# A change to a kernel

A Trainium2 kernel in Tile for eight cores. Each change is traced through the code before it is run; then its result is given, and at the end why.

## The inputs

From the reference program:

~~~python
kernel_name = 'mk_audio_tower_d1_tok_audfeat512_r4_32d3b5'
~~~

The reference program's inputs, by name, type and shape, before any split over the cores:

~~~text
x: bfloat16 [128, 256, 128]
L0_tok_W: bfloat16 [1, 128]
L0_tok_b: bfloat16 [1]
L0_attn_W_Q: bfloat16 [128, 128]
L0_attn_W_K: bfloat16 [128, 128]
L0_attn_W_V: bfloat16 [128, 128]
L0_attn_W_G: bfloat16 [128, 128]
L0_attn_W_O: bfloat16 [128, 128]
L0_attn_gn_weight: bfloat16 [128]
L0_attn_gn_bias: bfloat16 [128]
L0_ffn_Wg: bfloat16 [128, 8]
L0_ffn_W1: bfloat16 [8, 128, 512]
L0_ffn_b1: bfloat16 [8, 512]
L0_ffn_W2: bfloat16 [8, 512, 128]
L0_ffn_b2: bfloat16 [8, 128]
L0_ffn_ln_g: bfloat16 [128]
L0_ffn_ln_b: bfloat16 [128]
L0_ffn_out_g: bfloat16 [128]
L0_ffn_out_b: bfloat16 [128]
~~~

## The kernel

This version passes the check below.

~~~python
import heapq
import numpy as np
import ml_dtypes
from concourse import mybir
BF = mybir.dt.bfloat16
F32 = mybir.dt.float32
U32 = mybir.dt.uint32
I32 = mybir.dt.int32
ACT = mybir.ActivationFunctionType
OP = mybir.AluOpType
EPS = 1e-5
G = 2
NB = 16
NBG = NB // G
TG = 512 // G
TI = TG // 128
NBLK = 2 * NBG
NEARLY = 3
PREP = 0.75
def input_shard_spec():
    return {"x": (("core_a", "core_b", "hbm"), None, None)}
def _consts():
    p = np.arange(128)
    ident = np.eye(128, dtype=np.float32)
    g16 = np.where((p[:, None] // 16) == np.arange(8)[None, :], 1.0 / 16, 0.0)
    gam = 1.0 - np.exp2(-5.0 - np.arange(8))
    t = np.arange(32)
    d = t[None, :] - t[:, None]
    decay = np.stack([np.where(d >= 0, np.exp(d * np.log(gm)), 0.0) * 0.25 for gm in gam], axis=1)
    decay = np.tile(decay.reshape(32, 256), (4, 1))
    dmask = np.zeros((128, NBLK), np.float32)
    rowoff = np.zeros((128, 1), np.float32)
    for i in range(NBLK):
        r = 32 * (i % 4) + i // 4
        dmask[r, i] = 1.0
        rowoff[r] = 128.0 * (i % 2)
    c1 = np.concatenate([ident, dmask, g16], axis=1).astype(ml_dtypes.bfloat16)
    bmask = ((p[:, None] // 32) % 2 == np.arange(2)[None, :]).astype(np.float32)
    iot = np.stack([2.0 * p, 2.0 * p + 1], axis=1)
    e8 = np.tile(np.arange(8)[None, :], (128, 1))
    cf = np.concatenate([iot, rowoff, np.full((128, 1), EPS), e8, np.full((128, 16), -0.5),
                         np.full((128, 4), 0.5), bmask], axis=1).astype(np.float32)
    return c1, cf, decay.astype(np.float32)
def kernel(tc, ins, outs):
    nc = tc.nc
    V, S, P, T, Y = nc.vector, nc.scalar, nc.gpsimd, nc.tensor, nc.sync
    x, out = ins["x"], outs[0]
    c1n, cfn, dcn = _consts()
    c1d = nc.inline_tensor(c1n, name="c1d")
    dcd = nc.inline_tensor(dcn, name="dcd")
    cfd = nc.inline_tensor(cfn, name="cfd")
    with tc.sbuf_pool(name="w", bufs=1) as wp, tc.sbuf_pool(name="s", bufs=1) as sp, \
            tc.psum_pool(name="pf", bufs=2) as pf, tc.psum_pool(name="pb", bufs=1) as pb, \
            tc.psum_pool(name="po", bufs=2) as po:
        def single(g, shape, dt, name):
            if g == 0:
                return po.tile(shape, dt, name=name, tag="op")
            return pf.tile(shape, dt, name=name, tag="f")
        def double(k, shape, dt, name):
            return pb.tile(shape, dt, name=name, tag=f"h{k % 2}")
        xs = wp.tile([128, NB, 2, 128], BF, name="xs")
        c1 = wp.tile([128, c1n.shape[1]], BF, name="c1")
        decay = wp.tile([128, 8, 32], F32, name="decay")
        cf = wp.tile([128, cfn.shape[1]], F32, name="cf")
        wz = wp.tile([128, 63], BF, name="wz")
        onesb = wp.tile([128, 128], BF, name="onesb")
        wkqg = wp.tile([128, 5, 128], BF, name="wkqg")
        wvi = wp.tile([128, 2, 128], BF, name="wvi")
        vz = [wp.tile([128, TI, 2, 4, 64], BF, name=f"vz{g}") for g in range(G)]
        onesrow = wp.tile([1, 512], BF, name="onesrow")
        o128 = wp.tile([1, 128], BF, name="o128")
        V.memset(wz[:], 0.0)
        V.memset(onesb[:], 1.0)
        V.memset(wkqg[:, 0:4, :], 0.0)
        for g in range(G):
            V.memset(vz[g][:], 0.0)
        V.memset(onesrow[:], 1.0)
        V.memset(o128[:], 1.0 / 128)
        vec = wp.tile([128, 4], BF, name="vec")
        col = lambda n: ins[n].rearrange("(d o) -> d o", o=1)
        S.dma_start(out=c1[:], in_=c1d[:, :])
        S.dma_start(out=wz[:, 31:32], in_=ins["L0_tok_W"].rearrange("o d -> d o"))
        S.dma_start(out=cf[:], in_=cfd[:, :])
        S.preload_act_table(ACT.Gelu_apprx_tanh)
        wqkvg = wp.tile([128, 4, 128], BF, name="wqkvg")
        w1 = wp.tile([128, 8, 512], BF, name="w1")
        for q in range(4):
            Y.dma_start(out=xs[:, 4 * q:4 * q + 4, :, :].rearrange("p b r d -> p b (r d)"),
                        in_=x[4 * q:4 * q + 4].rearrange("b (p r) d -> p b (r d)", r=2))
            if q == 1:
                for i, n in enumerate(["W_K", "W_Q", "W_V", "W_G"]):
                    Y.dma_start(out=wqkvg[:, i, :], in_=ins["L0_attn_" + n][:, :])
        for i, n in enumerate(["L0_ffn_ln_g", "L0_ffn_ln_b", "L0_attn_gn_weight"]):
            P.dma_start(out=vec[:, i:i + 1], in_=col(n))
        b1 = wp.tile([1, 4096], BF, name="b1")
        P.dma_start(out=b1[:], in_=ins["L0_ffn_b1"].rearrange("(o e) h -> o (e h)", o=1))
        P.dma_start(out=decay[:].rearrange("p h t -> p (h t)"), in_=dcd[:, :])
        gnb = wp.tile([1, 128], BF, name="gnb")
        P.dma_start(out=gnb[:], in_=ins["L0_attn_gn_bias"].rearrange("(o d) -> o d", o=1))
        wg = wp.tile([128, 8], BF, name="wg")
        P.dma_start(out=wg[:], in_=ins["L0_ffn_Wg"][:, :])
        b2 = wp.tile([8, 128], BF, name="b2")
        P.dma_start(out=b2[:], in_=ins["L0_ffn_b2"][:, :])
        for q in range(2):
            Y.dma_start(out=w1[:, 4 * q:4 * q + 4, :], in_=ins["L0_ffn_W1"][4 * q:4 * q + 4].rearrange("e d h -> d e h"))
        wo0 = wp.tile([128, 128], BF, name="wo0")
        Y.dma_start(out=wo0[:], in_=ins["L0_attn_W_O"][:, :])
        ogb = wp.tile([128, 2, 128], BF, name="ogb")
        Y.dma_start(out=ogb[:, 0, :], in_=ins["L0_ffn_out_g"].rearrange("(o d) -> o d", o=1).broadcast_to([128, 128]))
        Y.dma_start(out=ogb[:, 1, :], in_=ins["L0_ffn_out_b"].rearrange("(o d) -> o d", o=1).broadcast_to([128, 128]))
        w2 = wp.tile([128, 8, 4, 128], BF, name="w2")
        for q in range(2):
            Y.dma_start(out=w2[:, 4 * q:4 * q + 4].rearrange("p e c d -> p e (c d)"),
                        in_=ins["L0_ffn_W2"][4 * q:4 * q + 4].rearrange("e (p c) d -> p e (c d)", c=4))
        identb, dmask, g16 = c1[:, 0:128], c1[:, 128:128 + NBLK], c1[:, 128 + NBLK:136 + NBLK]
        iot, rowoff, epsc, e8, mh, ph, bmask = (cf[:, 0:2], cf[:, 2:3], cf[:, 3:4], cf[:, 4:12], cf[:, 12:28], cf[:, 28:32],
                                                cf[:, 32:34])
        identf = wp.tile([128, 128], F32, name="identf")
        jcb = wp.tile([128, 128], BF, name="jcb")
        vecf = wp.tile([128, 4], F32, name="vecf")
        mm = wp.tile([128, 128], BF, name="mm")
        lnb128 = wp.tile([128, 1], F32, name="lnb128")
        wgf = wp.tile([128, 8], F32, name="wgf")
        wo = wp.tile([128, 128], BF, name="wo")
        w1p = wp.tile([128, 8, 512], BF, name="w1p")
        lng, lnb, gnw = (vecf[:, i:i + 1] for i in range(3))
        st = [dict() for _ in range(G)]
        def prep_a():
            V.tensor_scalar(out=jcb[:], in0=identb, scalar1=-1.0 / 128, scalar2=None, op0=OP.add)
            P.tensor_copy(out=wvi[:, 1, :], in_=identb)
            P.tensor_copy(out=identf[:], in_=identb)
            P.tensor_copy(out=vecf[:, 0:3], in_=vec[:, 0:3])
            P.tensor_scalar(out=lnb128[:], in0=lnb, scalar1=1.0 / 128, scalar2=None, op0=OP.mult)
            P.tensor_scalar(out=mm[:], in0=jcb[:], scalar1=lng, scalar2=lnb128[:], op0=OP.mult, op1=OP.add)
            P.tensor_copy(out=wgf[:], in_=wg[:])
            P.tensor_scalar(out=wo[:], in0=wo0[:], scalar1=0.5, scalar2=None, op0=OP.mult)
        def centre():
            ps = pf.tile([128, 4, 128], F32, name="wps", tag="f")
            T.matmul(ps[:].rearrange("p a b -> p (a b)"), lhsT=jcb[:], rhs=wqkvg[:].rearrange("p a b -> p (a b)"), start=True, stop=True)
            yield 0.7
            vs = wp.tile([128, 8], F32, name="vs")
            vc = wp.tile([128, 128], F32, name="vc")
            S.copy(out=vc[:], in_=ps[:, 2, :])
            yield 0.3
            V.tensor_reduce(out=vs[:], in_=vc[:].rearrange("p (h k) -> p h k", k=16), axis=mybir.AxisListType.X, op=OP.add)
            yield 0.3
            pr = lambda a: a.rearrange("p (h e k) -> p h e k", e=2, k=16)
            for e in range(2):
                S.copy(out=pr(wkqg[:, e, :])[:, :, e, :], in_=pr(ps[:, 0, :])[:, :, e, :])
            pr2 = lambda a: a.rearrange("p (g r k) -> p g r k", r=2, k=32)
            for r in range(2):
                S.copy(out=pr2(wkqg[:, 2 + r, :])[:, :, r, :], in_=pr2(ps[:, 1, :])[:, :, r, :])
            V.scalar_tensor_tensor(out=wvi[:, 0, :].rearrange("p (h k) -> p h k", k=16),
                                   in0=vs[:].unsqueeze(2).broadcast_to([128, 8, 16]), scalar=-1.0 / 16,
                                   in1=vc[:].rearrange("p (h k) -> p h k", k=16), op0=OP.mult, op1=OP.add)
            yield 0.6
            S.copy(out=wkqg[:, 4, :], in_=ps[:, 3, :])
        def prep_w1(k, es):
            ps = double(k, [128, 2, 512], F32, "w1ps")
            for e in es:
                T.matmul(ps[:, e % 2], lhsT=mm[:], rhs=w1[:, e, :], start=True, stop=False)
                T.matmul(ps[:, e % 2], lhsT=o128[:], rhs=b1[:, 512 * e:512 * e + 512], start=False, stop=True)
                S.copy(out=w1p[:, e, :], in_=ps[:, e % 2])
                yield PREP
        def front(g):
            t, b0, s = str(g), g * NBG, st[g]
            sb = lambda shape, dt, name: sp.tile(shape, dt, name=name + t)
            xT = sb([128, NBG, 2, 128], BF, "xT")
            sc = single(g, [128, 128], F32, "sc")
            tp = []
            for q in range(2):
                tp.append(double(q, [128, 2, 1024], BF, "tp"))
                for bl in range(4):
                    for r in range(2):
                        c = (bl % 2 * 2 + r) * 128
                        T.transpose(tp[q][:, bl // 2, c:c + 128], xs[:, b0 + 4 * q + bl, r, :], identb)
                if q == 0:
                    yield 1.0
                dst = xT[:, 4 * q:4 * q + 4].rearrange("p b r t -> p (b r t)")
                if g == 0:
                    V.tensor_copy(out=dst[:, 0:512], in_=tp[q][:, 0, 0:512])
                else:
                    S.copy(out=dst[:, 0:512], in_=tp[q][:, 0, 0:512])
                S.copy(out=dst[:, 512:1024], in_=tp[q][:, 1, 0:512])
            yield 1.0
            for i in range(NBLK):
                bl, half = i // 2, i % 2
                j, k = i % 4, i // 4
                T.matmul(sc[32 * j:32 * j + 32, :].rearrange("p (t r) -> p r t", r=2), lhsT=wz[:, 31 - k:63 - k],
                         rhs=xT[:, bl, :, 64 * half:64 * half + 64],
                         start=(k == 0), stop=(k == NBLK // 4 - 1), tile_position=(0, 32 * j))
                if i == 7:
                    yield 0.8
            yield 0.5
            m = sb([128, 2, 8], F32, "m")
            idx = sb([128, 2, 8], U32, "idx")
            mr = sb([128, 128], F32, "mr")
            V.max(out=m[:, 0, :], in_=sc[:])
            yield 0.33
            V.match_replace(out=mr[:], in_to_replace=m[:, 0, :], in_values=sc[:], imm_value=-3.0e38)
            yield 0.2
            V.max_index(out=idx[:, 0, :], in_max=m[:, 0, :], in_values=sc[:])
            V.max(out=m[:, 1, :], in_=mr[:])
            yield 0.53
            V.max_index(out=idx[:, 1, :], in_max=m[:, 1, :], in_values=mr[:])
            yield 0.33
            ir = sb([128, NBLK, 16], BF, "ir")
            V.scalar_tensor_tensor(out=ir[:], in0=idx[:].rearrange("p a b -> p (a b)").unsqueeze(1).broadcast_to([128, NBLK, 16]),
                                   scalar=rowoff, in1=dmask.unsqueeze(2).broadcast_to([128, NBLK, 16]), op0=OP.add, op1=OP.mult)
            yield 0.55
            ib = single(g, [128, NBLK * 16], F32, "ib")
            T.matmul(ib[:], lhsT=onesb[:], rhs=ir[:].rearrange("p i j -> p (i j)"), start=True, stop=True)
            yield 0.4
            ibs = sb([128, NBLK * 16], BF, "ibs")
            S.copy(out=ibs[:], in_=ib[:])
            yield 0.42
            oh = sb([128, 2, NBG, 32], BF, "oh")
            for r in range(2):
                V.tensor_scalar(out=oh[:, r].rearrange("p b j -> p (b j)"), in0=ibs[:], scalar1=iot[:, r:r + 1], scalar2=None, op0=OP.is_equal)
            yield 0.55
            hp = single(g, [128, TG], F32, "hp")
            for b in range(NBG):
                for r in range(2):
                    T.matmul(hp[:, 32 * b:32 * b + 32], lhsT=xs[:, b0 + b, r, :], rhs=oh[:, r, b, :], start=(r == 0), stop=(r == 1))
            yield 0.65
            hT = sb([128, TG], BF, "hT")
            S.copy(out=hT[:], in_=hp[:])
            yield 0.45
            hv = []
            for i in range(TI):
                hv.append(single(g, [128, 2, 128], F32, f"hv{i}"))
                T.matmul(hv[i][:].rearrange("p a b -> p (a b)"), lhsT=hT[:, 128 * i:128 * i + 128],
                         rhs=wvi[:].rearrange("p a b -> p (a b)"), start=True, stop=True)
            kq = double(g, [128, 4, TG], F32, "kq")
            for i in (2, 3, 0, 1):
                T.matmul(kq[:, i, :], lhsT=wkqg[:, i, :], rhs=hT[:], start=True, stop=True)
            yield 0.45
            s6 = sb([128, TI, 6], F32, "s6a")
            mv = sb([128, TI, 2], F32, "mva")
            for i in range(TI):
                V.bn_stats(out=s6[:, i, :], in_=hv[i][:, 1, :])
            yield 0.4
            for i in range(TI):
                V.bn_aggr(out=mv[:, i, :], in_=s6[:, i, :])
            kE = sb([128, 2, TG], BF, "kE")
            qT = sb([128, 2, TG], BF, "qT")
            S.copy(out=qT[:], in_=kq[:, 2:4, :])
            S.copy(out=kE[:], in_=kq[:, 0:2, :])
            yield 0.3
            ve = sb([128, TI], F32, "ve")
            r2 = sb([128, TI], F32, "r2")
            rs = sb([128, TI], F32, "rs")
            er = sb([128, TI], F32, "er")
            r2m = sb([128, TI, 2], F32, "r2m")
            V.tensor_scalar(out=ve[:], in0=mv[:, :, 1], scalar1=EPS, scalar2=None, op0=OP.add)
            yield 0.2
            P.tensor_tensor(out=rs[:], in0=ve[:], in1=mh[:, 0:TI], op=OP.pow)
            P.tensor_scalar(out=er[:], in0=ve[:], scalar1=EPS, scalar2=None, op0=OP.mult)
            V.reciprocal(out=r2[:], in_=ve[:])
            yield 0.2
            V.tensor_tensor(out=r2m[:], in0=r2[:].unsqueeze(2).broadcast_to([128, TI, 2]), in1=bmask.unsqueeze(1).broadcast_to([128, TI, 2]), op=OP.mult)
            yield 0.2
            for i in range(TI):
                src = hv[i][:, 0, :].rearrange("p (h e k) -> p h e k", e=2, k=16)
                dst = [vz[g][:, i, r].rearrange("p h (x k) -> p h x k", k=16)[:, :, ::3, :] for r in range(2)]
                for r in range(2):
                    if i == 0:
                        V.tensor_scalar(out=dst[r], in0=src, scalar1=r2m[:, i, r:r + 1], scalar2=None, op0=OP.mult)
                    else:
                        S.activation(out=dst[r], in_=src, func=ACT.Copy, scale=r2m[:, i, r:r + 1])
            pm = sb([128, 2, TI, 2, 2, 32], BF, "pm")
            s_ = double(g, [128, 2, 512], F32, "s_")
            for i in range(TI):
                for r in range(2):
                    for e in range(2):
                        for bl in range(4):
                            for gg in range(2):
                                b, c = 4 * i + bl, 32 * (4 * i + 2 * r + e)
                                T.matmul(s_[32 * bl:32 * bl + 32, gg, c:c + 32], lhsT=kE[64 * gg:64 * gg + 64, e, 32 * b:32 * b + 32],
                                         rhs=qT[64 * gg:64 * gg + 64, r, 32 * b:32 * b + 32], start=True, stop=True,
                                         tile_position=(64 * gg, 32 * bl))
            yield 0.6
            for i in range(TI):
                V.tensor_tensor(out=pm[:, :, i].rearrange("p g r e t -> p g (r e t)"), in0=s_[:, :, 128 * i:128 * i + 128],
                                in1=decay[:].rearrange("p (g h) t -> p g (h t)", g=2), op=OP.mult)
            xa = sb([128, TI, 128], BF, "xa")
            for i in range(TI):
                S.activation(out=xa[:, i, :], in_=hv[i][:, 1, :], func=ACT.Copy, scale=rs[:, i:i + 1])
            yield 0.85
            rp = double(g, [128, 2, 512], F32, "rp")
            for i in range(TI):
                for bp in range(2):
                    for e in range(2):
                        for hp_ in range(4):
                            for g2 in range(2):
                                c = 32 * (2 * i + bp)
                                T.matmul(rp[32 * hp_:32 * hp_ + 32, g2, c:c + 32], lhsT=vz[g][64 * g2:64 * g2 + 64, i, bp, hp_, 32 * e:32 * e + 32],
                                         rhs=pm[64 * g2:64 * g2 + 64, hp_ // 2, i, hp_ % 2, e, :], start=(e == 0), stop=(e == 1),
                                         tile_position=(64 * g2, 32 * hp_))
            R = single(g, [128, TG], BF, "R")
            for i in range(TI):
                T.transpose(R[:, 128 * i:128 * i + 128], xa[:, i, :], identb)
            yield 0.55
            rpv = rp[:, :, 0:128].rearrange("p g (i x) -> p i g x", i=TI)
            shp = lambda a: a.rearrange("p (i g x) -> p i g x", i=TI, g=2)
            sq = sb([128, TG], BF, "sq")
            S.activation(out=shp(sq[:]), in_=rpv, func=ACT.Square)
            yield 0.45
            rgb = single(g, [128, 512], F32, "rgb")
            vr = rgb[:, TG:TG + TI * 8].rearrange("p (i h) -> p i h", i=TI)
            for i in range(TI):
                T.matmul(vr[:, i, :], lhsT=sq[:, 128 * i:128 * i + 128], rhs=g16, start=True, stop=True)
            xaT = sb([128, TG], BF, "xaT")
            S.copy(out=xaT[:], in_=R[:])
            yield 0.35
            vre = sb([128, TI, 8], F32, "vre")
            rgt = sb([128, TI, 8], F32, "rgt")
            ta = sb([128, TI, 8], F32, "ta")
            rc = sb([128, TG], F32, "rc")
            V.tensor_tensor(out=vre[:], in0=vr, in1=er[:].unsqueeze(2).broadcast_to([128, TI, 8]), op=OP.add)
            yield 0.2
            V.tensor_scalar(out=rgt[:].bitcast(I32), in0=vre[:].bitcast(I32), scalar1=-0.5, scalar2=1597463007.0, op0=OP.mult, op1=OP.add)
            gp = single(g, [128, TG], F32, "gp")
            T.matmul(gp[:], lhsT=wkqg[:, 4, :], rhs=xaT[:], start=True, stop=False)
            T.matmul(gp[:], lhsT=gnb[:], rhs=onesrow[:, :TG], start=False, stop=False)
            yield 0.2
            for k in range(2):
                V.tensor_tensor(out=ta[:], in0=rgt[:], in1=rgt[:], op=OP.mult)
                yield 0.21
                V.scalar_tensor_tensor(out=ta[:], in0=ta[:], scalar=-0.5, in1=vre[:], op0=OP.mult, op1=OP.mult)
                yield 0.21
                V.scalar_tensor_tensor(out=rgt[:], in0=ta[:], scalar=1.5, in1=rgt[:], op0=OP.add, op1=OP.mult)
                yield 0.21
            rgx = sb([128, TI, 8, 16], BF, "rgx")
            V.tensor_copy(out=rgx[:], in_=rgt[:].unsqueeze(3).broadcast_to([128, TI, 8, 16]))
            V.tensor_scalar(out=shp(rc[:]), in0=rpv, scalar1=gnw, scalar2=None, op0=OP.mult)
            yield 0.35
            for i in range(TI):
                T.matmul(rgb[:, 128 * i:128 * i + 128], lhsT=rgx[:, i].rearrange("p h k -> p (h k)"), rhs=identb, start=True, stop=True)
            yield 0.4
            nrm = sb([128, TG], BF, "nrm")
            V.tensor_tensor(out=nrm[:], in0=rgb[:, 0:TG], in1=rc[:], op=OP.mult)
            s["free"] = True
            yield 0.5
            T.matmul(gp[:], lhsT=identb, rhs=nrm[:], start=False, stop=True)
            yield 0.4
            th = sb([128, TG], F32, "th")
            S.activation(out=th[:], in_=gp[:], func=ACT.Tanh, scale=0.5)
            yield 0.42
            sil = sb([128, TG], BF, "sil")
            V.scalar_tensor_tensor(out=sil[:], in0=th[:], scalar=1.0, in1=gp[:], op0=OP.add, op1=OP.mult)
            h2 = single(g, [128, TI, 128], F32, "h2")
            yield 0.5
            for i in range(TI):
                T.matmul(h2[:, i, :], lhsT=sil[:, i::TI], rhs=wo[:], start=True, stop=False)
                T.matmul(h2[:, i, :], lhsT=hT[:, i::TI], rhs=identb, start=False, stop=True)
            yield 0.6
            s6 = sb([128, TI, 6], F32, "s6b")
            mv2 = sb([128, TI, 2], F32, "mvb")
            for i in range(TI):
                V.bn_stats(out=s6[:, i, :], in_=h2[:, i, :])
            yield 0.4
            for i in range(TI):
                V.bn_aggr(out=mv2[:, i, :], in_=s6[:, i, :])
            yield 0.3
            v2 = sb([128, TI], F32, "v2")
            rz = sb([128, TI], F32, "rz")
            q = sb([128, TI], F32, "q")
            rho = sb([128, TI], F32, "rho")
            V.tensor_scalar(out=v2[:], in0=mv2[:, :, 1], scalar1=1.0 + EPS, scalar2=EPS * EPS, op0=OP.mult, op1=OP.add)
            yield 0.2
            P.tensor_tensor(out=rz[:], in0=v2[:], in1=mh[:, 0:TI], op=OP.pow)
            V.tensor_scalar(out=q[:], in0=mv2[:, :, 1], scalar1=EPS, scalar2=None, op0=OP.add)
            h2b = sb([128, TI, 128], F32, "h2b")
            V.tensor_tensor(out=h2b[:], in0=h2[:], in1=ogb[:, 1, :].unsqueeze(1).broadcast_to([128, TI, 128]), op=OP.add)
            V.reciprocal(out=q[:], in_=q[:])
            yield 0.9
            z = sb([128, TI, 128], F32, "z")
            zp = single(g, [128, TG], F32, "zp")
            for i in range(TI):
                V.tensor_scalar(out=z[:, i, :], in0=h2[:, i, :], scalar1=mv2[:, i, 0:1], scalar2=rz[:, i:i + 1], op0=OP.subtract, op1=OP.mult)
                yield 0.35
                T.transpose(zp[:, 128 * i:128 * i + 128], z[:, i, :], identf)
            yield 0.5
            zT = sb([128, TG], BF, "zT")
            S.activation(out=zT[:], in_=zp[:], func=ACT.Copy, bias=1.0)
            s["zT"] = zT
            yield 0.3
            xnT = sb([128, TG], F32, "xnT")
            V.tensor_scalar(out=xnT[:], in0=zp[:], scalar1=lng, scalar2=lnb, op0=OP.mult, op1=OP.add)
            V.tensor_tensor(out=q[:], in0=q[:], in1=v2[:], op=OP.mult)
            P.tensor_tensor(out=rho[:], in0=q[:], in1=ph[:, 0:TI], op=OP.pow)
            acc = sb([128, TI, 128], F32, "acc")
            for i in range(TI):
                P.tensor_scalar(out=acc[:, i, :], in0=z[:, i, :], scalar1=rho[:, i:i + 1], scalar2=None, op0=OP.mult)
            yield 0.6
            lp = single(g, [128, TI, 8], F32, "lp")
            for i in range(TI):
                T.matmul(lp[:, i, :], lhsT=xnT[:, 128 * i:128 * i + 128], rhs=wgf[:], start=True, stop=True)
            yield 0.6
            lg = sb([128, TI, 8], F32, "lg")
            V.tensor_copy(out=lg[:], in_=lp[:])
            yield 0.21
            mx = sb([128, TI, 8], F32, "mx")
            mi = sb([128, TI, 8], U32, "mi")
            for i in range(TI):
                V.max(out=mx[:, i, :], in_=lg[:, i, :])
            yield 0.29
            dl = sb([128, TI, 2], F32, "dl")
            V.tensor_tensor(out=dl[:], in0=mx[:, :, 0:2], in1=mx[:, :, 0:2][:, :, ::-1], op=OP.subtract)
            for i in range(TI):
                V.max_index(out=mi[:, i, :], in_max=mx[:, i, :], in_values=lg[:, i, :])
            yield 0.2
            cn = sb([128, TI, 2], F32, "cn")
            S.activation(out=cn[:], in_=dl[:], func=ACT.Tanh, scale=0.5)
            ee = sb([128, TI, 2, 8], F32, "ee")
            cw = sb([128, TI, 8], F32, "cw")
            cq = sb([128, TI, 2], F32, "cq")
            for k in range(2):
                V.tensor_tensor(out=ee[:, :, k, :], in0=e8.unsqueeze(1).broadcast_to([128, TI, 8]),
                                in1=mi[:, :, k:k + 1].broadcast_to([128, TI, 8]), op=OP.is_equal)
            yield 0.3
            V.tensor_scalar(out=cq[:], in0=cn[:], scalar1=0.5, scalar2=0.5, op0=OP.mult, op1=OP.add)
            yield 0.2
            V.tensor_tensor(out=ee[:], in0=ee[:], in1=cq[:].unsqueeze(3).broadcast_to([128, TI, 2, 8]), op=OP.mult)
            yield 0.25
            V.tensor_tensor(out=cw[:], in0=ee[:, :, 0, :], in1=ee[:, :, 1, :], op=OP.add)
            yield 0.3
            cp = single(g, [8, TG], F32, "cp")
            for i in range(TI):
                T.transpose(cp[:, 128 * i:128 * i + 128], cw[:, i, :], identf)
            yield 0.5
            cT = sb([8, TG], BF, "cT")
            V.tensor_copy(out=cT[:], in_=cp[:])
            yield 0.5
            bp_ = single(g, [128, TI, 128], F32, "bp")
            for i in range(TI):
                T.matmul(bp_[:, i, :], lhsT=cT[:, 128 * i:128 * i + 128], rhs=b2[:], start=True, stop=True)
            yield 0.45
            V.tensor_tensor(out=acc[:], in0=acc[:], in1=bp_[:], op=OP.add)
            s.update(cw=cw, acc=acc, h2b=h2b)
        def moe():
            items = [(g, e) for g in range(G) for e in range(8)]
            hbs = {}
            def up(k):
                g, e = items[k]
                hb = hbs[k] = sp.tile([128, 4, TG], BF, name="hb", tag="hb", bufs=4)
                ps = double(k, [128, 4, TG], F32, "hps")
                for c in range(4):
                    T.matmul(ps[:, c, :], lhsT=w1p[:, e, c::4], rhs=st[g]["zT"][:], start=True, stop=True)
                S.activation(out=hb[:], in_=ps[:], func=ACT.Gelu_apprx_tanh)
            for k in range(len(items) + 2):
                if k < len(items):
                    while "zT" not in st[items[k][0]]:
                        yield 0.1
                    up(k)
                if k >= 2:
                    g, e = items[k - 2]
                    s = st[g]
                    while "cw" not in s:
                        yield 0.1
                    op_ = po.tile([128, TI, 128], F32, name="op", tag="op")
                    for i in range(TI):
                        for c in range(4):
                            T.matmul(op_[:, i, :], lhsT=hbs[k - 2][:, c, 128 * i:128 * i + 128], rhs=w2[:, e, c, :], start=(c == 0), stop=(c == 3))
                    yield 0.3
                    for i in range(TI):
                        V.scalar_tensor_tensor(out=s["acc"][:, i, :], in0=op_[:, i, :], scalar=s["cw"][:, i, e:e + 1], in1=s["acc"][:, i, :], op0=OP.mult, op1=OP.add)
                    if e == 7:
                        s["done"] = True
                    yield 0.75
                else:
                    yield 0.6
        def finish(g):
            s = st[g]
            while "done" not in s:
                yield 0.1
            t = str(g)
            acc, h2b = s["acc"], s["h2b"]
            s6 = sp.tile([128, TI, 6], F32, name="s6c" + t)
            mv3 = sp.tile([128, TI, 2], F32, name="mvc" + t)
            for i in range(TI):
                V.bn_stats(out=s6[:, i, :], in_=acc[:, i, :])
            yield 0.5
            for i in range(TI):
                V.bn_aggr(out=mv3[:, i, :], in_=s6[:, i, :])
            yield 0.5
            r3 = sp.tile([128, TI], F32, name="r3" + t)
            if g == G - 1:
                S.activation(out=r3[:], in_=mv3[:, :, 1], func=ACT.Abs_reciprocal_sqrt, bias=epsc, scale=1.0)
            else:
                V.tensor_scalar(out=r3[:], in0=mv3[:, :, 1], scalar1=EPS, scalar2=None, op0=OP.add)
                P.tensor_tensor(out=r3[:], in0=r3[:], in1=mh[:, 0:TI], op=OP.pow)
            u = sp.tile([128, TI, 128], F32, name="u" + t)
            o = sp.tile([128, TI, 128], BF, name="o" + t)
            for i in range(TI):
                V.scalar_tensor_tensor(out=u[:, i, :], in0=acc[:, i, :], scalar=mv3[:, i, 0:1], in1=ogb[:, 0, :], op0=OP.subtract, op1=OP.mult)
                yield 0.5
            yield 0.5
            for i in range(TI):
                V.scalar_tensor_tensor(out=o[:, i, :], in0=u[:, i, :], scalar=r3[:, i:i + 1], in1=h2b[:, i, :], op0=OP.mult, op1=OP.add)
                yield 0.5
            s["o"] = o
        def prep_late():
            while "free" not in st[0]:
                yield 0.1
            yield from prep_w1(0, range(NEARLY, 8))
        def start_moe():
            while "zT" not in st[0]:
                yield 0.1
            yield 0.2
            yield from moe()
        prep_a()
        heap = []
        for k, (t0, gen) in enumerate([(11.6, front(0)), (13.8, centre()), (14.4, front(1)), (17.6, prep_w1(1, range(NEARLY))),
                                       (17.6, prep_late()), (17.6, start_moe()), (30.0, finish(0)), (30.0, finish(1))]):
            heapq.heappush(heap, (t0, k, gen))
        engines = {mybir.EngineType.PE, mybir.EngineType.DVE, mybir.EngineType.Activation, mybir.EngineType.Pool}
        with tc.manual_schedule(engines=engines):
            while heap:
                t0, k, gen = heapq.heappop(heap)
                try:
                    heapq.heappush(heap, (t0 + next(gen), k, gen))
                except StopIteration:
                    pass
        ev = [wp.tile([128, 8, TI * 128], BF, name=f"every{g}") for g in range(G)]
        orow = out.rearrange("b t d -> (b t) d").rearrange("(r g p i) d -> g p r (i d)", r=8, g=G, p=128)
        with tc.collective(replica_groups=[list(range(8))], shared_outs=[e[:] for e in ev], sems=G) as cc:
            sems = cc.sems
            for g in range(G):
                cc.remote_dma_broadcast_einops(ev[g][:], st[g]["o"][:].rearrange("p i d -> p (i d)"), remote_sem=sems[g], repeat="R p f -> S p R f")
            for g in range(G):
                cc.wait_inc(sems[g], 16, acquire=[ev[g][:]])
                Y.dma_start(out=orow[g], in_=ev[g][:])
~~~

## The check

Each version is built for the chip and then run in the instruction-level simulator with its race detector on. The run must end, and the outputs must be finite and agree with the reference within bounds. A version can fail by a data race, a semaphore race, a deadlock, NaN or inf, wrong values, a read of memory that it has not written, or a refusal by the build. The simulator fills memory that was never written with NaN and refuses most reads of bytes that still belong to an earlier tile. Tile gives a tile its slot at its first write; tiles of one tag take their slots in the order in which the code first writes them, while other ready work may be reordered; a deadlock over slots is found when the kernel is built. The race detector takes semaphore waits and drains, with what follows from them, as order. Queue order serves between TensorE's matmuls and transposes, except in the row-tile case below; on another engine it does not order a compute instruction's write after an earlier compute instruction's read, whatever the distance. It also counts as data races, when nothing orders them, two engines on one PSUM bank and 32-partition quadrant, reads included; two matmuls from different row tiles of one tiling mode into one bank and quadrant; and two Pool instructions in which different Q7 cores both read or both write the same 16 partitions, the cores being counted from each operand's start partition. A wait on an engine's compute instruction covers its earlier compute instructions. Most reads of SBUF or PSUM bytes last written under another tensor's name are refused, padding included.

## Change 1, to the kernel above

~~~diff
--- before.py
+++ after.py
@@ -15,8 +15,8 @@
 TG = 512 // G
 TI = TG // 128
 NBLK = 2 * NBG
-NEARLY = 3
-PREP = 0.75
+NEARLY = 8
+PREP = 0.85
 def input_shard_spec():
     return {"x": (("core_a", "core_b", "hbm"), None, None)}
 def _consts():
@@ -78,37 +78,40 @@
         V.memset(o128[:], 1.0 / 128)
         vec = wp.tile([128, 4], BF, name="vec")
         col = lambda n: ins[n].rearrange("(d o) -> d o", o=1)
-        S.dma_start(out=c1[:], in_=c1d[:, :])
-        S.dma_start(out=wz[:, 31:32], in_=ins["L0_tok_W"].rearrange("o d -> d o"))
-        S.dma_start(out=cf[:], in_=cfd[:, :])
-        S.preload_act_table(ACT.Gelu_apprx_tanh)
         wqkvg = wp.tile([128, 4, 128], BF, name="wqkvg")
         w1 = wp.tile([128, 8, 512], BF, name="w1")
-        for q in range(4):
+        b1 = wp.tile([1, 4096], BF, name="b1")
+        gnb = wp.tile([1, 128], BF, name="gnb")
+        wg = wp.tile([128, 8], BF, name="wg")
+        b2 = wp.tile([8, 128], BF, name="b2")
+        wo0 = wp.tile([128, 128], BF, name="wo0")
+        ogb = wp.tile([128, 2, 128], BF, name="ogb")
+        w2 = wp.tile([128, 8, 4, 128], BF, name="w2")
+        def load_x(q):
             Y.dma_start(out=xs[:, 4 * q:4 * q + 4, :, :].rearrange("p b r d -> p b (r d)"),
                         in_=x[4 * q:4 * q + 4].rearrange("b (p r) d -> p b (r d)", r=2))
-            if q == 1:
-                for i, n in enumerate(["W_K", "W_Q", "W_V", "W_G"]):
-                    Y.dma_start(out=wqkvg[:, i, :], in_=ins["L0_attn_" + n][:, :])
+        S.dma_start(out=c1[:], in_=c1d[:, :])
+        load_x(0)
+        load_x(1)
         for i, n in enumerate(["L0_ffn_ln_g", "L0_ffn_ln_b", "L0_attn_gn_weight"]):
             P.dma_start(out=vec[:, i:i + 1], in_=col(n))
-        b1 = wp.tile([1, 4096], BF, name="b1")
-        P.dma_start(out=b1[:], in_=ins["L0_ffn_b1"].rearrange("(o e) h -> o (e h)", o=1))
-        P.dma_start(out=decay[:].rearrange("p h t -> p (h t)"), in_=dcd[:, :])
-        gnb = wp.tile([1, 128], BF, name="gnb")
-        P.dma_start(out=gnb[:], in_=ins["L0_attn_gn_bias"].rearrange("(o d) -> o d", o=1))
-        wg = wp.tile([128, 8], BF, name="wg")
-        P.dma_start(out=wg[:], in_=ins["L0_ffn_Wg"][:, :])
-        b2 = wp.tile([8, 128], BF, name="b2")
-        P.dma_start(out=b2[:], in_=ins["L0_ffn_b2"][:, :])
+        S.dma_start(out=wz[:, 31:32], in_=ins["L0_tok_W"].rearrange("o d -> d o"))
+        S.dma_start(out=b1[:], in_=ins["L0_ffn_b1"].rearrange("(o e) h -> o (e h)", o=1))
+        S.preload_act_table(ACT.Gelu_apprx_tanh)
+        for i, n in enumerate(["W_K", "W_Q", "W_V", "W_G"]):
+            P.dma_start(out=wqkvg[:, i, :], in_=ins["L0_attn_" + n][:, :])
         for q in range(2):
             Y.dma_start(out=w1[:, 4 * q:4 * q + 4, :], in_=ins["L0_ffn_W1"][4 * q:4 * q + 4].rearrange("e d h -> d e h"))
-        wo0 = wp.tile([128, 128], BF, name="wo0")
+        Y.dma_start(out=cf[:], in_=cfd[:, :])
+        load_x(2)
+        load_x(3)
+        P.dma_start(out=decay[:].rearrange("p h t -> p (h t)"), in_=dcd[:, :])
+        P.dma_start(out=gnb[:], in_=ins["L0_attn_gn_bias"].rearrange("(o d) -> o d", o=1))
+        P.dma_start(out=wg[:], in_=ins["L0_ffn_Wg"][:, :])
+        P.dma_start(out=b2[:], in_=ins["L0_ffn_b2"][:, :])
         Y.dma_start(out=wo0[:], in_=ins["L0_attn_W_O"][:, :])
-        ogb = wp.tile([128, 2, 128], BF, name="ogb")
         Y.dma_start(out=ogb[:, 0, :], in_=ins["L0_ffn_out_g"].rearrange("(o d) -> o d", o=1).broadcast_to([128, 128]))
         Y.dma_start(out=ogb[:, 1, :], in_=ins["L0_ffn_out_b"].rearrange("(o d) -> o d", o=1).broadcast_to([128, 128]))
-        w2 = wp.tile([128, 8, 4, 128], BF, name="w2")
         for q in range(2):
             Y.dma_start(out=w2[:, 4 * q:4 * q + 4].rearrange("p e c d -> p e (c d)"),
                         in_=ins["L0_ffn_W2"][4 * q:4 * q + 4].rearrange("e (p c) d -> p e (c d)", c=4))
@@ -127,11 +130,13 @@
         st = [dict() for _ in range(G)]
         def prep_a():
             V.tensor_scalar(out=jcb[:], in0=identb, scalar1=-1.0 / 128, scalar2=None, op0=OP.add)
-            P.tensor_copy(out=wvi[:, 1, :], in_=identb)
-            P.tensor_copy(out=identf[:], in_=identb)
+            yield 1.5
             P.tensor_copy(out=vecf[:, 0:3], in_=vec[:, 0:3])
             P.tensor_scalar(out=lnb128[:], in0=lnb, scalar1=1.0 / 128, scalar2=None, op0=OP.mult)
             P.tensor_scalar(out=mm[:], in0=jcb[:], scalar1=lng, scalar2=lnb128[:], op0=OP.mult, op1=OP.add)
+            P.tensor_copy(out=wvi[:, 1, :], in_=identb)
+            P.tensor_copy(out=identf[:], in_=identb)
+            yield 10.0
             P.tensor_copy(out=wgf[:], in_=wg[:])
             P.tensor_scalar(out=wo[:], in0=wo0[:], scalar1=0.5, scalar2=None, op0=OP.mult)
         def centre():
@@ -158,10 +163,11 @@
         def prep_w1(k, es):
             ps = double(k, [128, 2, 512], F32, "w1ps")
             for e in es:
-                T.matmul(ps[:, e % 2], lhsT=mm[:], rhs=w1[:, e, :], start=True, stop=False)
-                T.matmul(ps[:, e % 2], lhsT=o128[:], rhs=b1[:, 512 * e:512 * e + 512], start=False, stop=True)
+                for j in range(0, 512, 256):
+                    T.matmul(ps[:, e % 2, j:j + 256], lhsT=mm[:], rhs=w1[:, e, j:j + 256], start=True, stop=False)
+                    T.matmul(ps[:, e % 2, j:j + 256], lhsT=o128[:], rhs=b1[:, 512 * e + j:512 * e + j + 256], start=False, stop=True)
+                    yield PREP / 2
                 S.copy(out=w1p[:, e, :], in_=ps[:, e % 2])
-                yield PREP
         def front(g):
             t, b0, s = str(g), g * NBG, st[g]
             sb = lambda shape, dt, name: sp.tile(shape, dt, name=name + t)
@@ -510,9 +516,8 @@
                 yield 0.1
             yield 0.2
             yield from moe()
-        prep_a()
         heap = []
-        for k, (t0, gen) in enumerate([(11.6, front(0)), (13.8, centre()), (14.4, front(1)), (17.6, prep_w1(1, range(NEARLY))),
+        for k, (t0, gen) in enumerate([(11.5, prep_a()), (11.6, front(0)), (15.5, centre()), (15.3, prep_w1(1, range(NEARLY))), (17.3, front(1)),
                                        (17.6, prep_late()), (17.6, start_moe()), (30.0, finish(0)), (30.0, finish(1))]):
             heapq.heappush(heap, (t0, k, gen))
         engines = {mybir.EngineType.PE, mybir.EngineType.DVE, mybir.EngineType.Activation, mybir.EngineType.Pool}
~~~

### Trace

1. The hunks, in order.
 - Constants: `NEARLY` 3→8, `PREP` 0.75→0.85.
 - Loads: tile creations are hoisted. `load_x` replaces the loop. `cf` moves to Y, `b1` to S and `wqkvg` to P, and the order changes.
 - `prep_a` becomes a generator with `yield 1.5` and `yield 10.0`. The `wvi[:, 1, :]` and `identf` copies move after `mm`.
 - `prep_w1`: each 512-column product is split into two 256-column halves in the same PSUM bank, with a yield after each half. The yield after `S.copy` goes.
 - Heap: `prep_a` enters at 11.5, `centre` moves 13.8→15.5, `prep_w1(1, ...)` 17.6→15.3 and `front(1)` 14.4→17.3. PSUM tags touched by these times: `h0`, `h1`, `f`, `op`.

2. Loads. Every destination is still filled once, under the same name and with the same slices. `load_x(0..3)` covers `xs` blocks 0-15. `wqkvg[:, i, :]` from the Pool queue is a plain bf16 copy, as the `P.dma_start` of `wg` is. `wz[:, 31:32]` is still issued after `V.memset(wz[:], 0.0)`, and both go through one tile, so Tile orders that pair. All loads stand before the schedule block and therefore before any reader. This hunk closes.

3. `prep_a` in heap time. At 11.5 it writes `jcb`. At 13.0 it writes `vecf`, `lnb128`, `mm`, `wvi[:, 1, :]` and `identf`. At 23.0 it writes `wgf` and `wo`. Does any reader come earlier in the traced order?
 - `mm` is first read by `prep_w1` at 15.3.
 - `jcb` is read by `centre` at 15.5.
 - `wvi` is read by `front(0)` at the `hv` step. Summing its yields 11.6, 12.6, 13.6, 14.4, 14.9, 15.23, 15.43, 15.96, 16.29, 16.84, 17.24, 17.66, 18.21, 18.86 puts that step at 19.31.
 - `wo` is read at `h2`, about 28.1, and `wgf` at `lp`, later still.
All writes precede. `centre` steps at 15.5, 16.2, 16.5, 16.8 and 17.4, so `wkqg` and `wvi[:, 0, :]` are written before 19.31.

4. The split matmul. For one `e`, half `j=0` does start then stop, and half `j=256` does start then stop, in one 2 KiB bank. The Trainium skill's PSUM page says a start flag clears the bits of the whole bank but not the data. Does the second start spoil the first half? The first group has already received both its matmuls, `mm` and `o128`, before the second start, so nothing is left to accumulate. The bias slice `b1[:, 512 * e + j:512 * e + j + 256]` matches columns `j:j+256` of `w1[:, e]`. The copy after both halves reads the full 512 columns. Values are right.

5. `prep_late` now runs `prep_w1(0, range(8, 8))`. It calls `double` but writes nothing, so by the first-write rule that tile takes no slot. All of `w1p` 0-7 comes from the early call, whose copies end before the mixture stage begins (step 8). This closes.

6. The life of the early `w1ps` tile. `ps = double(k, [128, 2, 512], F32, "w1ps")` with k=1 is tag `h1` in pool `pb`, `bufs=1`: one slot of two banks. The tile is made once, outside the `e` loop, so it lives from its first matmul to its last copy. Times:
 - `e=0`: halves at 15.300 and 15.725, copy at 16.150, in the same step as the first half of `e=1`.
 - `e=3`: halves at 17.850 and 18.275, copy at 18.700.
 - `e=7`: halves at 21.250 and 21.675, copy at 22.100.
The tile therefore holds `h1` from 15.3 to 22.1 in written order.

7. Who else first writes an `h1` tile inside that interval? In `front`, `tp.append(double(q, [128, 2, 1024], BF, "tp"))` takes `h0` for q=0 and `h1` for q=1, whichever group it is.
 - `front(0)`: q=1 at 12.6, its transposes and both copies in the same step. It is finished before 15.3.
 - `front(1)`: q=0 at 17.3, then `yield 1.0`, then q=1 at 18.3. Its transposes write a new `h1` tile at 18.3.
At 18.3 `w1ps` has had `e=3`'s second half issued (18.275) and its copy not yet (18.700). The matmuls for `e=4` to `e=7` come later on TensorE.
 Could the new tile take another slot? `tc.psum_pool(name="pb", bufs=1)` gives one per tag. Could `w1ps` be released early? Its later accesses go through the same `ps` object, so its release depends on them. Could TensorE put the `w1ps` matmuls ahead of the transposes? The heap loop runs inside `tc.manual_schedule(engines=engines)`, which names PE; by name and by the care taken over times, that keeps each listed engine in written order. Then the transpose at 18.3 waits for the release of `w1ps`, and that release waits for matmuls standing behind the transpose in the TensorE stream. This is a cycle.
 The former numbers avoided it: `front(1)` q=1 came at 15.4, before `w1ps` began at 17.6, and `w1ps` ended at 19.85, before the next `h1` use near 22.1.

8. Remaining tag uses under the new times. `front(1)` is now 5.7 behind `front(0)`.
 - `h0`: `tp` of `front(1)` from 17.3, last copied at 18.3; `kq` of `front(0)` at 19.31. No overlap.
 - `h1`: `kq` of `front(1)` at 25.01, after 22.1; its `rp` is first written at 28.21 and last read by `rc` at 31.22. `front(0)` publishes `zT` near 31.7, so `up(0)` comes near 31.9 and `up(1)`, which wants `h1`, near 32.5. That is after 31.22.
 - `f`: `wps` of `centre` is last read at 17.4; `sc` of `front(1)` is first written at 19.3.
These all close, so the overlap in step 7 stands alone.

9. Weighing. Values, initialisation and operand legality of the changed lines hold. The extended `w1ps` tile on the single `h1` slot straddles the first write of `front(1)`'s second `tp` tile, and the heap times make this certain rather than timing-dependent. The remaining uncertainty is whether the manual schedule really pins TensorE order; if it let ready work pass, the `w1ps` matmuls could finish first and the kernel would run. The forecast is a slot deadlock, found while the kernel is built.

Verdict before the run: it deadlocks (chance of passing: 8 in 100).

### Result

The version deadlocked.

~~~text
concourse.bass_interp.DeadlockException: Deadlock detected!
Tile tp_300 (needed by I-301, InstMatmult from kernel.py::182) is waiting for a slot of tag 'h1' of pool 'pb' (bufs=1); all of that tag's slots are held by w1ps_226.
If the tiles on a line above must be live at the same time, raise bufs= for their tag or give some of them another tag.
Core 0, ins I-302, InstMatmult from kernel.py::182 deadlocked waiting for instruction I-301, InstMatmult from kernel.py::182 to start in instruction I-302
Core 0, ins I-303, InstMatmult from kernel.py::182 deadlocked waiting for instruction I-302, InstMatmult from kernel.py::182 to start in instruction I-303
Core 0, ins I-305, InstMatmult from kernel.py::182 deadlocked waiting for instruction I-303, InstMatmult from kernels/tile_own_4
~~~

## Trying a fix

Step 7 found this fault: w1ps_226 is the early `w1ps` tile, tp_300 with I-301 is the second `tp` tile of `front(1)`, and `h1` with bufs=1 is the slot. A repair must leave no `w1ps` tile unread across a yield; the message is cut.

~~~diff
--- before.py
+++ after.py
@@ -162,11 +162,11 @@
             S.copy(out=wkqg[:, 4, :], in_=ps[:, 3, :])
         def prep_w1(k, es):
-            ps = double(k, [128, 2, 512], F32, "w1ps")
             for e in es:
                 for j in range(0, 512, 256):
+                    ps = double(k, [128, 2, 512], F32, "w1ps")
                     T.matmul(ps[:, e % 2, j:j + 256], lhsT=mm[:], rhs=w1[:, e, j:j + 256], start=True, stop=False)
                     T.matmul(ps[:, e % 2, j:j + 256], lhsT=o128[:], rhs=b1[:, 512 * e + j:512 * e + j + 256], start=False, stop=True)
+                    S.copy(out=w1p[:, e, j:j + 256], in_=ps[:, e % 2, j:j + 256])
                     yield PREP / 2
-                S.copy(out=w1p[:, e, :], in_=ps[:, e % 2])
         def front(g):
             t, b0, s = str(g), g * NBG, st[g]
~~~

Each half now has its own tile, whose matmuls and copy precede the yield. The step at 18.275 is complete before `front(1)` writes `tp` at 18.3, and `tp` is copied before the next half at 18.700. The last half comes at 21.675, before `kq` at 25.01. PSUM size is unchanged, and the copies together cover all 512 columns. The new risks are twice as many copies and a fault hidden behind the first deadlock; later tag lives appear disjoint. Chance of passing: 90 in 100.

The patched version passed the check.

The run confirms that the build orders the program and the values hold; the patched version was not run on a chip. The patch cures the fault and keeps the new times and column halves. It gives up the overlap between one `w1ps` product and the previous one's copy. "A repair must leave no `w1ps` tile unread across a yield" is too strong: the fault needs only that no `w1ps` tile is live on `h1` when `front(1)` writes its second `tp` tile at 18.3. Another tag could also hold the product, but the tile could not move to `f` as it stands. It takes two banks, a slot of `f` is one bank, and `h0`, `h1`, `f` and `op` already use all eight banks.

## Why change 1 failed

The deciding rule is that a single slot stays held until its tile's last access, while TensorE keeps the written order. A later tile of that tag, written between those accesses, waits on work behind itself. The code and the message give this rule. Before the change, the last `w1ps` copy was written before `kq` of `front(1)` next took `h1`, so the lives on that slot were disjoint.

On a chip. The build stops while the instructions are being ordered, so no program exists and nothing reaches a chip.

The trace in hindsight. Steps 6 and 7 decided it. One number in step 7 is false: "`w1ps` ended at 19.85". In the former loop the copy preceded the yield, so its last access was at 17.6 + 2 × 0.75 = 19.1; 19.85 is the generator's final resume. The conclusion stands, as `kq` of `front(1)` came at 22.11, later than both. Step 7 also inferred from the name `manual_schedule` that TensorE keeps written order; the deadlock settles the doubt left open in step 9. The patched version passed, so the first deadlock hid no second fault that the check finds.

To carry over. When a change moves start times or lengthens a loop in a hand-ordered Tile schedule, list each single-slot tag's first and last accesses in written order, and look for another tile of that tag that is first written between them. Such a tile waits for the accesses that are left, and the build deadlocks where one of those stands behind it in an engine's written order, directly or through other waits.
